# A change to a kernel

A Trainium2 kernel in raw Bass. Each change is traced through the code before it is run; then its result is given, and at the end why.

## The inputs

From the reference program:

~~~python
kernel_name = 'mk_conv_attn_hybrid_d2_conv_nchw256_r2_1ec99b'
~~~

The reference program's inputs, by name, type and shape:

~~~text
x: float32 [32, 128, 32, 32]
L0_conv_Wq: float32 [128, 128]
L0_conv_bq: float32 [128]
L0_conv_Wk: float32 [128, 128]
L0_conv_bk: float32 [128]
L0_conv_Wv: float32 [128, 128]
L0_conv_bv: float32 [128]
L1_attn_in_proj_w: float32 [2, 512, 128]
L1_attn_conv_w: float32 [2, 256, 4]
L1_attn_conv_b: float32 [2, 256]
L1_attn_x_proj_w: float32 [2, 48, 256]
L1_attn_dt_proj_w: float32 [2, 256, 16]
L1_attn_dt_proj_b: float32 [2, 256]
L1_attn_A_log: float32 [2, 256, 16]
L1_attn_Dp: float32 [2, 256]
L1_attn_out_proj_w: float32 [2, 128, 256]
L1_attn_ln_g: float32 [128]
L1_attn_ln_b: float32 [128]
L1_attn_w1: float32 [256, 128]
L1_attn_b1: float32 [256]
L1_attn_w2: float32 [128, 256]
L1_attn_b2: float32 [128]
L1_ffn_attention_mask: float32 [8, 1, 1, 2048]
L1_ffn_wr: float32 [128, 1]
L1_ffn_br: float32 [1]
L1_ffn_w1: float32 [128, 512]
L1_ffn_b1: float32 [512]
L1_ffn_w2: float32 [512, 128]
L1_ffn_b2: float32 [128]
~~~

## The kernel

This version passes the check below. Parts that the changes do not touch are left out, as marked.

~~~python
import concourse.bass as bass
from concourse import mybir
from contextlib import ExitStack
import numpy as np
def conv_attn_mamba_mod_kernel(nc, I, out):
    fp32 = mybir.dt.float32
    bf16 = mybir.dt.bfloat16
    ALU = mybir.AluOpType
    ACT = mybir.ActivationFunctionType
    AX = mybir.AxisListType
    B, C, T = I["x"].shape
    P = 128
    NB = T // P
    BANK = 512
    NCH = T // BANK
    QB = BANK // P
# ... lines 17 to 20 left out
    HM = I["w1"].shape[1] // P
    HF = I["f_w1"].shape[1] // P
# ... lines 23 to 26 left out
    SLOPE = 0.01
# ... lines 28 to 37 left out
    DB, YA, Y, X = 0, 2, 4, 6
    def each(h):
        return tuple(2 * DS * k + h for k in range(QUARTERS))
    AT_YT = each(3)
    AT_SKIP = each(4)
    STEP_GATE = tuple((DS * k + 2, DS * k + 3) for k in range(QUARTERS))
    AT_CONV = ((5, 6, 7, 8, 10, 11, 12, 13),) + tuple(
        tuple(2 * DS * k + h for h in (5, 6, 7, 8, 9, 10, 11, 12)) for k in range(1, QUARTERS))
# ... lines 46 to 54 left out
    AT_DT = (21, 53, 87, 117)
    AT_DTCUT = (22, 54, 88, 118)
    AT_DTEXP = (22, 54, 88, 118)
    AT_DTMAX = (24, 56, 90, 120)
    AT_U = (25, 57, 91, 121)
    AT_UT = (26, 58, 92, 122)
    AT_UKEEP = (27, 59, 93, 123)
    STEP_CSTORE = (9, 25, 42, 57)
    AT_XT, AT_XTOK = 1, 2
    AT_Q, AT_QKEEP = 3, 4
    AT_K, AT_KKEEP = 7, 8
    AT_V, AT_VKEEP = 11, 12
    AT_S = tuple(14 + 6 * i for i in range(8))
    AT_MAX = tuple(15 + 6 * i for i in range(8))
    AT_EXP = tuple(15 + 6 * i for i in range(8))
    AT_PT = tuple(16 + 6 * i for i in range(8))
# ... lines 71 to 76 stand in the diff
    LN_APPLY = {0: (66, 67), 1: (26, 28), 2: (84, 85)}
    LN_TURN = {0: 83, 1: 64, 2: 88}
    LN_KEEP = {0: 84, 1: 65, 2: 89}
    STEP_MT = (5, 6)
    STEP_B2 = (9, 11)
    STEP_T1OLD = 7
    AT_W1 = (66, 69)
    AT_HID1 = (67, 70)
    AT_LEAKY = (68, 71)
    AT_W2 = (73, 75)
    AT_T2 = 77
    STEP_BASE = (43, 45)
    AT_W, AT_WKEEP = 91, 92
    AT_WTURN, AT_WCOL = 93, 94
    AT_RANK = tuple(96 + 2 * j for j in range(8))
    AT_WK = 112
    AT_HID = (96, 98, 101, 103)
    AT_GELU = (97, 99, 102, 104)
    AT_FFN = (106, 108, 109, 110)
    AT_T3 = (112, 113)
    AT_OUT, AT_OUTKEEP = 117, 118
    STEP_STORE = 59
    def due(slots, g):
        return [part for part, at in enumerate(slots) if at == g]
    ctx = ExitStack()
    with ctx:
        def sb(name, shape, dtype=fp32):
            return ctx.enter_context(nc.sbuf_tensor(name, shape, dtype))
        turn_sems = []
        def sem(name):
            s = ctx.enter_context(nc.semaphore(name))
            turn_sems.append(s)
            return s
        ident = sb("ident", [P, P])
        below = sb("below", [P, P])
        ones_row = sb("ones_row", [1, P])
# ... lines 113 to 129 left out
        w1 = sb("w1", [C, HM * P])
        b1 = sb("b1", [P, HM])
        w2 = sb("w2", [P, HM, C])
# ... lines 133 to 136 left out
        f_w1 = sb("f_w1", [C, HF * P])
        f_b1 = sb("f_b1", [P, HF])
        f_w2 = sb("f_w2", [P, HF, C])
        f_b2 = sb("f_b2", [1, C])
        minus_half = sb("minus_half", [P, NB])
        x_in = sb("x_in", [C, T])
        q = sb("q", [C, T])
        k_all = sb("k_all", [C, T])
        v_tok = sb("v_tok", [P, NB, C])
        x_tok = sb("x_tok", [P, NB, C])
        probs = sb("probs", [P, T])
        probs_t = sb("probs_t", [P, NB, P])
        nmax = sb("nmax", [P, NB])
        rowsum = sb("rowsum", [P, NB])
        rinv = sb("rinv", [P, NB])
        t1 = sb("t1", [P, NB, C])
        t1_old = sb("t1_old", [P, NB, C])
        stats = sb("stats", [P, 3, NB, 6])
        mean_var = sb("mean_var", [P, 3, NB, 2])
        var_eps = sb("var_eps", [P, 3, NB])
        rstd = sb("rstd", [P, 3, NB])
        shift = sb("shift", [P, 3, NB])
# ... lines 159 to 164 left out
        u_tok = sb("u_tok", [P, 2, QB, DI])
        b_tok = sb("b_tok", [P, 2, QB, DS])
        ub = sb("ub", [P, 2, QB, DI])
# ... lines 168 to 171 left out
        y_tok = sb("y_tok", [P, QB, DI])
        m_sum = sb("m_sum", [P, NB, C])
        res = sb("res", [P, NB, C])
# ... lines 175 to 177 left out
        hid = sb("hid", [P, HF, T])
        compared = sb("compared", [P, 2, T], bf16)
        tied = sb("tied", [P, 2, P], bf16)
        heavier = sb("heavier", [P, 3, NB])
        w_col = sb("w_col", [P, NB])
        w_kept = sb("w_kept", [P, NB])
        def by_block(tile):
            return tile.rearrange("p (b c) -> p b c", c=C)
        m_normed, n2 = by_block(tile_a[:, :]), by_block(tile_a[:, :])
        n2c, out_s = tile_b[:, :], tile_b[:, :]
        h1 = hid[:, HM, :]
        in_cols = hid[:, 0:DIRS * DI // T + 1, :].rearrange("p a t -> p (a t)")[:, 0:DIRS * DI].rearrange(
            "p (r e) -> p r e", r=DIRS)
        ln_tile = {0: (t1, x_tok), 1: (m_sum, m_normed), 2: (res, n2)}
        c_rows = nc.dram_tensor("c_rows", [QUARTERS, DS, BANK], fp32).ap()
        ps = ctx.enter_context(nc.psum_tensor("ps", [P, 8, BANK], fp32))
        def banks(n):
            return ps[:, n:n + 2, :].rearrange("p b c -> p (b c)")
        def blocks(n):
            return by_block(banks(n))
        def cols(c):
            return slice(c * BANK, (c + 1) * BANK)
# ... lines 200 to 202 left out
        with nc.Block() as block:
            loads = [
                (wq[:], I["wq"]), (wk[:], I["wk"]), (wv[:], I["wv"]),
                (bq[:], I["bq"]), (bk[:], I["bk"]),
                (bv_rows[:], I["bv"].to_broadcast([P, C])),
                (in_cols, I["in_proj"][:, :, 0:DI].rearrange("r c e -> c r e")),
                (w_z[:], I["in_proj"][:, :, DI:2 * DI].rearrange("r c e -> c r e")),
                (w_conv[:].rearrange("p r k e -> p (r k e)"), I["conv_rows"].to_broadcast([P, DIRS * KCONV * DI])),
# ... lines 211 to 215 left out
                (w1[:], I["w1"]), (b1[:], I["b1"]), (w2[:], I["w2"]), (b2_rows[:], I["b2"].to_broadcast([P, C])),
                (wr[:], I["wr"]), (br[:], I["br"].to_broadcast([P, 1])),
                (f_w1[:], I["f_w1"]), (f_b1[:], I["f_b1"]), (f_w2[:], I["f_w2"]), (f_b2[:], I["f_b2"]),
# ... lines 219 to 229 left out
            def _(pool):
                pool.memset(ident[:], 0.0).then_inc(zeroed, 1)
                pool.memset(below[:], 1.0).then_inc(zeroed, 1)
                pool.memset(ones_row[:], 1.0)
# ... lines 234 to 242 left out
            def _(act):
                act.wait_ge(loaded, 16 * len(loads))
                act.activation(a_neg[:], a_neg[:], ACT.Exp).then_inc(setup_exp, 1)
            @block.vector
            def _(dve):
                dve.wait_ge(loaded, 16 * len(loads))
                dve.tensor_scalar(bq[:], bq[:], SCALE, None, ALU.mult)
                dve.tensor_copy(wr_cols[:], wr[:].to_broadcast([C, P]))
                for r in range(DIRS):
                    for tap in range(KCONV):
                        dve.tensor_tensor(w_conv[:, r, tap, :], w_conv[:, r, tap, :], in_cols[:, r, :], ALU.mult)
                dve.wait_ge(setup_exp, 1)
                dve.tensor_scalar(a_neg[:], a_neg[:], -1.0, None, ALU.mult)
        x_loaded, stored = sem("x_loaded"), sem("stored")
        xt_made, xt_kept = sem("xt_made"), sem("xt_kept")
        q_made, k_made, v_made = sem("q_made"), sem("k_made"), sem("v_made")
        q_kept, k_kept, v_kept = sem("q_kept"), sem("k_kept"), sem("v_kept")
        scores_made, max_made, probs_made = sem("scores_made"), sem("max_made"), sem("probs_made")
        probs_turned, probs_kept = sem("probs_turned"), sem("probs_kept")
        attn_made, rinv_made, t1_made = sem("attn_made"), sem("rinv_made"), sem("t1_made")
        t1_moved = sem("t1_moved")
        ln_stats = [sem(f"ln_stats{n}") for n in range(3)]
        ln_var = [sem(f"ln_var{n}") for n in range(3)]
        ln_eps = [sem(f"ln_eps{n}") for n in range(3)]
        ln_rstd = [sem(f"ln_rstd{n}") for n in range(3)]
        ln_made = [sem(f"ln_made{n}") for n in range(3)]
        ln_turned = [sem(f"ln_turned{n}") for n in range(3)]
        ln_kept = [sem(f"ln_kept{n}") for n in range(3)]
        xc_made, xc_kept = sem("xc_made"), sem("xc_kept")
        rows_made, rows_kept, c_stored = sem("rows_made"), sem("rows_kept"), sem("c_stored")
        b_made, b_kept = sem("b_made"), sem("b_kept")
        dt_made, dt_cut, dt_log, dt_kept = sem("dt_made"), sem("dt_cut"), sem("dt_log"), sem("dt_kept")
        dt_exp = sem("dt_exp")
        u_made, u_turned, u_kept = sem("u_made"), sem("u_turned"), sem("u_kept")
        z_made, z_kept = sem("z_made"), sem("z_kept")
        y_turned, y_skip, y_gated = sem("y_turned"), sem("y_skip"), sem("y_gated")
        m_made, m_kept = sem("m_made"), sem("m_kept")
        ub_made, ub_made_pool = sem("ub_made"), sem("ub_made_pool")
        dbx_made, da_made, h_made = sem("dbx_made"), sem("da_made"), sem("h_made")
        c_loaded = [sem(f"c_loaded{n}") for n in range(RING)]
        g_made, y_made, y_kept = sem("g_made"), sem("y_made"), sem("y_kept")
        mt_made, b2_added = sem("mt_made"), sem("b2_added")
        hid1_made, hid1_kept, hid1_leaky = sem("hid1_made"), sem("hid1_kept"), sem("hid1_leaky")
        mlp_made, t2_made, base_made = sem("mlp_made"), sem("t2_made"), sem("base_made")
        w_made, w_row_kept, w_turned, w_col_kept = (sem(n) for n in ("w_made", "w_row_kept", "w_turned", "w_col_kept"))
        counted, summed, w_kept_made = sem("counted"), sem("summed"), sem("w_kept_made")
        hid2_made, hid2_kept, ffn_made, t3_made = (sem(n) for n in ("hid2_made", "hid2_kept", "ffn_made", "t3_made"))
        out_turned, out_kept = sem("out_turned"), sem("out_kept")
        def split(n):
            k, s = divmod(n, DS)
# ... lines 293 to 301 stand in the diff
                return per * closed.index(k) + amount
            def gates(k, per, amount):
                return per * k + amount
            after = ALL + LEAD if nxt else ALL
            with nc.Block() as block:
                @block.sync
                def _(sp):
                    def load_c(n):
                        k, s = divmod(n, DS)
                        if s == 0 and n:
                            sp.wait_ge(c_stored, prep(k - 1, 16, 16))
                        if now and (n >= RING or last and n == RING - 1):
                            sp.wait_ge(g_made, n - RING + 1 + left)
                        sp.dma_start(c_all[:, n % RING, :], c_rows[k % QUARTERS, s:s + 1, :].to_broadcast([P, BANK])
                                     ).then_inc(c_loaded[n % RING], 16)
                    def aside(step):
                        for k in due(STEP_CSTORE, step):
# ... lines 319 to 321 left out
                        if step == STEP_T1OLD and now:
                            if last:
                                sp.wait_ge(mt_made, 2)
                            sp.dma_start(t1_old[:], t1[:]).then_inc(t1_moved, 16)
# ... lines 326 to 330 left out
                    for step in range(ALL):
                        aside(step)
                        if step == 0 and now:
# ... lines 334 to 337 left out
                    if nxt and not now:
                        for n in range(AHEAD):
                            load_c(ALL + n)
                    if now:
                        sp.wait_ge(t1_moved, 16)
                    for n in range(RING if now else AHEAD if nxt else 0):
                        sp.wait_ge(c_loaded[n], 16 * (1 if not now else ALL // RING - (n < AHEAD and not nxt)))
# ... lines 345 to 347 left out
                def _(pe):
                    def mm(o, a, b, first=True, last=True):
                        return nc.tensor.matmul(o, a, b, start=first, stop=last)
                    def flip(o, src):
                        return nc.tensor.transpose(o, src, ident[:])
                    def add_flip(o, src, first, last):
                        return nc.tensor.matmul(o, src, ident[:], start=first, stop=last, is_transpose=True)
                    def turn_ub(n, half):
                        if half == 0 and now:
# ... lines 357 to 359 left out
                        elif half == 0:
                            pe.wait_ge(ub_made, n - ALL + 1)
                            pe.wait_ge(ub_made_pool, n - ALL + 1)
                        if now:
                            pe.wait_ge(h_made, NH * (n - 1) + half + 1)
                        for b in range(QB):
                            t = flip(ps[:, DB + half, b * P:(b + 1) * P], ub[:, n % 2, b, half * P:(half + 1) * P])
                        t.then_inc(dbx_made, 1)
                    def add_y(n):
# ... lines 369 to 372 left out
                        for b in range(QB):
                            for half in range(NH):
                                t = add_flip(banks(YA)[:, b * DI + half * P:b * DI + (half + 1) * P],
# ... lines 376 to 384 left out
                    def gate(k):
                        r, c = divmod(k, NCH)
                        for half in range(NH):
# ... lines 388 to 391 left out
                            t = mm(ps[:, Y + half, :], w_z[:, r, half * P:(half + 1) * P], tokens(r, PAD, c))
                        t.then_inc(z_made, 1)
                    def turn_blocks(src, bank):
                        for i in range(NB):
                            t = flip(banks(bank)[:, i * P:(i + 1) * P], src[:, i, :])
                        return t
                    def turn_y(k):
# ... lines 399 to 401 left out
                        for half in range(NH):
                            for b in range(QB):
                                t = flip(ps[:, Y + half, b * P:(b + 1) * P], y_tok[:, b, half * P:(half + 1) * P])
                        t.then_inc(y_turned, 1)
                    def project(k):
# ... lines 407 to 410 left out
                        elif k and k in prepared:
                            pe.wait_ge(z_kept, gates(k if k < QUARTERS - 2 else k + 1, NH, NH))
                        for b in range(QB):
                            for half in range(NH):
                                t = mm(ps[:, Y + 1, b * C:(b + 1) * C], xc[:, slot, half, b * P:(b + 1) * P],
# ... lines 416 to 422 left out
                    def prepare(at, k):
                        r, c = divmod((k + 1) % QUARTERS, NCH)
                        slot = (k + 1) % QUARTERS
                        for part in due(AT_CONV[k], at):
# ... lines 427 to 433 left out
                            t = mm(ps[:, Y + half, :], w_conv[:, r, tap, half * P:(half + 1) * P], tokens(r, tap, c),
# ... lines 435 to 437 left out
                        if at == AT_ROWS[k]:
# ... lines 439 to 441 left out
                            for half in range(NH):
                                t = mm(ps[0:XROWS, Y, :], w_rows[:, r, half, :], xc[:, slot, half, :],
                                       half == 0, half == NH - 1)
                            t.then_inc(rows_made, 1)
                        if at == AT_B[k]:
# ... lines 447 to 449 left out
                            elif k < QUARTERS - 1:
                                pe.wait_ge(z_kept, gates(k, NH, NH))
                            for b in range(QB):
                                t = nc.tensor.transpose(ps[:, Y + 1, b * QUAD:(b + 1) * QUAD],
                                                        rows[0:QUAD, b * P:(b + 1) * P], ident[0:QUAD, 0:QUAD])
                            t.then_inc(b_made, 1)
                        if at == AT_DT[k]:
                            pe.wait_ge(rows_kept, prep(k, 1, 1))
                            for half in range(NH):
# ... lines 459 to 461 left out
                                mm(ps[:, Y + half, :], w_dt[at_row, r, :], rows[at_row, :]).then_inc(dt_made, 1)
                        if at == AT_UT[k]:
                            pe.wait_ge(u_made, prep(k, 1, 1))
                            for b in range(QB):
                                for half in range(NH):
                                    t = flip(banks(Y)[:, b * DI + half * P:b * DI + (half + 1) * P],
                                             u[:, half, b * P:(b + 1) * P])
                            t.then_inc(u_turned, 1)
                    def finish_last(at):
                        if at == LN_TURN[1]:
                            pe.wait_ge(ln_made[1], NB)
                            if nxt:
                                pe.wait_ge(t1_made, NB)
                            turn_blocks(m_normed, X).then_inc(ln_turned[1], 1)
                        for o in due(AT_W1, at):
                            if o == 0:
                                pe.wait_ge(ln_kept[1], 1)
                            else:
                                pe.wait_ge(hid1_kept, o)
                            for c in range(NCH):
                                t = mm(ps[:, X + c, :], w1[:, o * P:(o + 1) * P], h1[:, cols(c)])
                            t.then_inc(hid1_made, 1)
                        for part in due(AT_W2, at):
                            pe.wait_ge(hid1_leaky, HM)
                            for b in range(QB):
                                i = QB * part + b
                                for o in range(HM):
                                    t = mm(ps[:, X + part, b * C:(b + 1) * C], hid[:, o, i * P:(i + 1) * P], w2[:, o, :],
                                           o == 0, o == HM - 1)
                            t.then_inc(mlp_made, 1)
                        if at == LN_TURN[2]:
                            pe.wait_ge(ln_made[2], NB)
                            pe.wait_ge(ln_kept[0] if nxt else t2_made, 1)
                            turn_blocks(n2, X).then_inc(ln_turned[2], 1)
                        if at == AT_W:
                            pe.wait_ge(ln_kept[2], 1)
                            for c in range(NCH):
                                t = mm(ps[:, X + c, :], wr_cols[:], n2c[:, cols(c)])
                            t.then_inc(w_made, 1)
                        if at == AT_WTURN:
                            pe.wait_ge(w_row_kept, 1)
                            for i in range(NB):
                                t = nc.tensor.transpose(ps[:, X, i:i + 1], w_row[0:1, i * P:(i + 1) * P],
                                                        ident[0:1, 0:1])
                            t.then_inc(w_turned, 1)
                        for o in due(AT_HID, at):
                            if o == 0:
                                pe.wait_ge(w_col_kept, 1)
                            else:
                                pe.wait_ge(hid2_kept, o)
                            for c in range(NCH):
                                t = mm(ps[:, X + c, :], f_w1[:, o * P:(o + 1) * P], n2c[:, cols(c)])
                            t.then_inc(hid2_made, 1)
# ... lines 515 to 525 stand in the diff
                            turn_blocks(res, X).then_inc(out_turned, 1)
                    def attend_next(at):
                        if at == AT_XT:
                            pe.wait_ge(x_loaded, 16)
                            for i in range(NB):
                                t = flip(banks(X)[:, i * C:(i + 1) * C], x_in[:, i * P:(i + 1) * P])
                            t.then_inc(xt_made, 1)
                        if at == AT_Q:
                            pe.wait_ge(xt_kept, 1)
                            for c in range(NCH):
                                t = mm(ps[:, X + c, :], wq[:], x_in[:, cols(c)])
                            t.then_inc(q_made, 1)
                        if at == AT_K:
                            pe.wait_ge(q_kept, 1)
                            for c in range(NCH):
                                t = mm(ps[:, X + c, :], wk[:], x_in[:, cols(c)])
                            t.then_inc(k_made, 1)
                        if at == AT_V:
                            pe.wait_ge(k_kept, 1)
# ... lines 545 to 567 stand in the diff
                            if now:
                                pe.wait_ge(z_kept, gates(QUARTERS - 1, NH, NH))
                            if last:
                                pe.wait_ge(t2_made, 1)
                            turn_blocks(x_tok, X).then_inc(ln_turned[0], 1)
                    def aside(at):
                        for k in closed:
                            close(at, k)
                        for k in prepared:
                            prepare(at, k)
                        if now:
                            for k in due(AT_Z, at):
                                gate(k)
                        if nxt:
                            attend_next(at)
                        if last:
                            finish_last(at)
                    if last and not now:
# ... lines 586 to 595 left out
                    if not now:
# ... lines 597 to 602 left out
                def _(act):
# ... lines 604 to 608 left out
                    def decay(n, half):
# ... lines 610 to 612 left out
                        if now:
                            act.wait_ge(h_made, NH * (n - 2) + half + 1)
                        exp_tables()
                        act.activation(da[:, n % 2, half, :], dt[:, slot, half, :], ACT.Exp,
                                       scale=a_neg[:, r, half, s:s + 1]).then_inc(da_made, 1)
                    def scale_u(n):
# ... lines 619 to 622 left out
                        if now and n > LEAD:
                            act.wait_ge(dbx_made, NH * (n - 2))
                        for b in range(QB - 1):
# ... lines 626 to 628 left out
                    def normalize(at, n):
                        src, dst = ln_tile[n]
                        for part in due(LN_APPLY[n], at):
# ... lines 632 to 634 left out
                            for i in range(QB * part, QB * (part + 1)):
                                act.activation(dst[:, i, :], src[:, i, :], ACT.Identity, bias=shift[:, n, i:i + 1],
                                               scale=rstd[:, n, i:i + 1]).then_inc(ln_made[n], 1)
                    def prepare(at, k):
                        r, slot, side = (k + 1) % QUARTERS // NCH, (k + 1) % QUARTERS, (k + 1) % 2
                        if at == AT_XC[k]:
                            if k == QUARTERS - 2 and last:
                                act.wait_ge(m_made, closing(0, 1, 1))
                            if k == QUARTERS - 1 and now:
                                act.wait_ge(m_made, closing(1, 1, 1))
                            other_tables[0] = True
                            for half in range(NH):
                                act.wait_ge(xc_made, prep(k, NH, half + 1))
                                act.activation(xc[:, slot, half, :], ps[:, Y + half, :], ACT.Silu,
                                               bias=conv_b[:, r, half:half + 1]).then_inc(xc_kept, 1)
                        if at == AT_ROWKEEP[k]:
                            act.wait_ge(rows_made, prep(k, 1, 1))
                            if k and now:
                                act.wait_ge(dt_made, prep(k - 1, NH, NH))
                                act.wait_ge(c_stored, prep(k - 1, 16, 16))
                            act.activation(rows[:], ps[0:XROWS, Y, :], ACT.Copy).then_inc(rows_kept, 1)
                        if at == AT_DTEXP[k]:
                            exp_tables()
                            act.wait_ge(dt_cut, prep(k, NH, NH))
                            act.activation(dt[:, side, :, :], dt[:, side, :, :], ACT.Exp).then_inc(dt_exp, 1)
                            act.wait_ge(dt_exp, prep(k, 1, 1))
                            act.activation(dt[:, side, :, :], dt[:, side, :, :], ACT.Ln, bias=1.0).then_inc(dt_log, 1)
                    def finish_last(at):
                        normalize(at, 1)
                        if at == LN_KEEP[1]:
                            act.wait_ge(ln_turned[1], 1)
                            act.activation(h1, banks(X), ACT.Identity, bias=ln_b[:], scale=ln_g[:]
                                           ).then_inc(ln_kept[1], 1)
                        for o in due(AT_HID1, at):
                            act.wait_ge(hid1_made, o + 1)
                            act.activation(hid[:, o, :], banks(X), ACT.Identity, bias=b1[:, o:o + 1]
                                           ).then_inc(hid1_kept, 1)
                        normalize(at, 2)
                        if at == LN_KEEP[2]:
                            act.wait_ge(ln_turned[2], 1)
                            act.activation(n2c, banks(X), ACT.Copy).then_inc(ln_kept[2], 1)
                        if at == AT_WKEEP:
                            act.wait_ge(w_made, 1)
                            act.activation(w_row[:], banks(X), ACT.Identity, bias=br[:]).then_inc(w_row_kept, 1)
                        for o in due(AT_GELU, at):
                            act.wait_ge(hid2_made, o + 1)
                            if o == 0:
                                act.wait_ge(mlp_made, 2)
                            other_tables[0] = True
                            act.activation(hid[:, o, :], banks(X), ACT.Gelu_apprx_tanh, bias=f_b1[:, o:o + 1]
                                           ).then_inc(hid2_kept, 1)
                        if at == AT_OUTKEEP:
                            act.wait_ge(out_turned, 1)
                            act.wait_ge(hid2_made, HF)
                            act.activation(out_s, banks(X), ACT.Copy).then_inc(out_kept, 1)
                    def attend_next(at):
                        if at == AT_QKEEP:
                            act.wait_ge(q_made, 1)
                            act.activation(q[:], banks(X), ACT.Identity, bias=bq[:], scale=SCALE).then_inc(q_kept, 1)
                        if at == AT_KKEEP:
                            act.wait_ge(k_made, 1)
                            act.activation(k_all[:], banks(X), ACT.Identity, bias=bk[:]).then_inc(k_kept, 1)
# ... lines 697 to 708 stand in the diff
                            act.wait_ge(ln_turned[0], 1)
                            act.activation(x_pad[:, PAD:PAD + T], banks(X), ACT.Copy).then_inc(ln_kept[0], 1)
                    def aside(at):
                        for k in prepared:
                            prepare(at, k)
                        if now:
                            for k in due(AT_ZKEEP, at):
                                if k == QUARTERS - 1 or last and k % NCH == 1:
                                    act.wait_ge(y_gated, closing((k - 1) % QUARTERS, NH, NH))
                                if k == QUARTERS - 2:
                                    act.wait_ge(y_gated, closing(k - 1, NH, NH))
                                act.wait_ge(z_made, gates(k, 1, 1))
                                other_tables[0] = True
                                for half in range(NH):
                                    act.activation(sz[:, k % NCH, half, :], ps[:, Y + half, :], ACT.Silu
# ... lines 724 to 736 left out
                    if not now:
# ... lines 738 to 745 left out
                def _(pool):
                    def scale_u(n):
# ... lines 748 to 751 left out
                        if now and n > LEAD:
                            pool.wait_ge(dbx_made, NH * (n - 2))
                        pool.tensor_scalar(ub[:, n % 2, QB - 1, :], u_tok[:, slot, QB - 1, :],
                                           b_tok[:, slot, QB - 1, s:s + 1], 1.0, ALU.mult, ALU.mult
                                           ).then_inc(ub_made_pool, 1)
                    def times_c(n):
# ... lines 758 to 765 left out
                        pool.tensor_tensor(g[:, n % 2, :, :], h[:, n % 2, :, at:at + BANK],
                                           c_all[:, n % RING, :].unsqueeze(1).to_broadcast([P, NH, BANK]), ALU.mult
                                           ).then_inc(g_made, 1)
                    def inverse_deviation(n):
                        pool.wait_ge(ln_var[n], NB)
                        pool.tensor_scalar(var_eps[:, n, :], mean_var[:, n, :, 1], EPS, None, ALU.add
                                           ).then_inc(ln_eps[n], 1)
                        pool.tensor_scalar(shift[:, n, :], mean_var[:, n, :, 0], -1.0, None, ALU.mult
# ... lines 774 to 777 left out
                        pool.tensor_tensor(shift[:, n, :], shift[:, n, :], rstd[:, n, :], ALU.mult).then_inc(ln_rstd[n], 1)
                    def half_sum(o, a, b, part):
                        some = slice(QB * part, QB * (part + 1))
                        return pool.tensor_tensor(o[:, some, :], a[:, some, :], b[:, some, :], ALU.add)
                    def aside(step):
                        for k in closed:
                            slot = (k - 1) % QUARTERS
                            for half in due(STEP_GATE[k], step):
# ... lines 786 to 788 left out
                                pool.tensor_tensor(xc[:, slot, half, :], xc[:, slot, half, :], sz[:, slot % NCH, half, :],
                                                   ALU.mult).then_inc(y_gated, 1)
                        if last:
                            for part in due(STEP_MT, step):
# ... lines 793 to 795 left out
                            for part in due(STEP_B2, step):
                                pool.wait_ge(mt_made, part + 1)
                                some = slice(QB * part, QB * (part + 1))
                                pool.tensor_tensor(res[:, some, :], res[:, some, :],
                                                   b2_rows[:].unsqueeze(1).to_broadcast([P, QB, C]), ALU.add
# ... lines 801 to 804 left out
                            for part in due(STEP_BASE, step):
                                pool.wait_ge(ln_made[2], NB)
# ... lines 807 to 817 left out
                    if not now:
# ... lines 819 to 824 left out
                def _(dve):
                    def scan(n, half):
# ... lines 827 to 839 left out
                        dve.tensor_tensor_scan(h[:, n % 2, half, at:at + BANK], da[:, n % 2, half, :],
                                               ps[:, DB + half, :], before, ALU.mult, ALU.add).then_inc(h_made, 1)
                    def keep_y(k):
# ... lines 843 to 845 left out
                        dve.tensor_copy(y_tok[:].rearrange("p b d -> p (b d)"), banks(YA)).then_inc(y_kept, 1)
                    def layer_norm(at, n):
                        src = ln_tile[n][0]
                        for part in due(LN_STATS[n], at):
                            if n == 0:
                                dve.wait_ge(t1_made, QB * (part + 1))
# ... lines 852 to 855 left out
                            for i in range(QB * part, QB * (part + 1)):
                                dve.bn_stats(stats[:, n, i, :], src[:, i, :]).then_inc(ln_stats[n], 1)
                        for part in due(LN_AGGR[n], at):
                            for i in range(QB * part, QB * (part + 1)):
                                dve.wait_ge(ln_stats[n], i + 1)
                                dve.bn_aggr(mean_var[:, n, i, :], stats[:, n, i, :]).then_inc(ln_var[n], 1)
                    def close(at, k):
                        slot = (k - 1) % QUARTERS
                        r, c = divmod(slot, NCH)
                        if at == AT_SKIP[k]:
                            dve.wait_ge(y_turned, closing(k, 1, 1))
                            for half in range(NH):
                                dve.scalar_tensor_tensor(xc[:, slot, half, :], xc[:, slot, half, :],
                                                         d_skip[:, r, half:half + 1], ps[:, Y + half, :],
                                                         ALU.mult, ALU.add).then_inc(y_skip, 1)
                        if at == AT_MKEEP[k]:
                            dve.wait_ge(m_made, closing(k, 1, 1))
                            some = slice(QB * c, QB * (c + 1))
                            if r == 0 and last:
                                dve.wait_ge(ln_made[1], NB)
# ... lines 876 to 878 left out
                            if r == 0:
                                dve.tensor_copy(m_sum[:, some, :], by_block(ps[:, Y + 1, :])).then_inc(m_kept, 1)
                            else:
                                dve.tensor_tensor(m_sum[:, some, :], by_block(ps[:, Y + 1, :]), m_sum[:, some, :], ALU.add
                                                  ).then_inc(m_kept, 1)
                    def prepare(at, k):
                        r, slot, side = (k + 1) % QUARTERS // NCH, (k + 1) % QUARTERS, (k + 1) % 2
                        done = DS * k - LEAD if now and k else 0
                        if at == AT_BKEEP[k]:
# ... lines 888 to 891 left out
                            dve.tensor_copy(b_tok[:, side, :, :], ps[:, Y + 1, 0:QB * QUAD].rearrange(
                                "p (b s) -> p b s", s=QUAD)[:, :, DR:DR + DS]).then_inc(b_kept, 1)
                        if at == AT_DTCUT[k]:
                            if done:
                                dve.wait_ge(da_made, NH * done)
                            for half in range(NH):
                                dve.wait_ge(dt_made, prep(k, NH, half + 1))
                                dve.tensor_scalar(dt[:, side, half, :], ps[:, Y + half, :], b_dt[:, r, half:half + 1],
                                                  EXP_MAX, ALU.add, ALU.min).then_inc(dt_cut, 1)
                        if at == AT_DTMAX[k]:
                            dve.wait_ge(dt_log, prep(k, 1, 1))
                            for half in range(NH):
                                dve.scalar_tensor_tensor(dt[:, side, half, :], ps[:, Y + half, :],
                                                         b_dt[:, r, half:half + 1], dt[:, side, half, :],
                                                         ALU.add, ALU.max).then_inc(dt_kept, 1)
                        if at == AT_U[k]:
                            dve.wait_ge(dt_kept, prep(k, NH, NH))
                            if k and now:
                                dve.wait_ge(u_turned, prep(k - 1, 1, 1))
                            dve.tensor_tensor(u[:], dt[:, side, :, :], xc[:, slot, :, :], ALU.mult).then_inc(u_made, 1)
                        if at == AT_UKEEP[k]:
                            dve.wait_ge(u_turned, prep(k, 1, 1))
                            dve.tensor_copy(u_tok[:, side, :, :].rearrange("p b d -> p (b d)"), banks(Y)
                                            ).then_inc(u_kept, 1)
                    def finish_last(at):
                        layer_norm(at, 1)
                        for o in due(AT_LEAKY, at):
                            dve.wait_ge(hid1_kept, o + 1)
                            dve.scalar_tensor_tensor(hid[:, o, :], hid[:, o, :], SLOPE, hid[:, o, :],
                                                     ALU.mult, ALU.max).then_inc(hid1_leaky, 1)
                        if at == AT_T2:
                            dve.wait_ge(b2_added, 2)
                            dve.wait_ge(mlp_made, 2)
                            dve.tensor_tensor(res[:], blocks(X), res[:], ALU.add).then_inc(t2_made, 1)
                        layer_norm(at, 2)
                        if at == AT_WCOL:
                            dve.wait_ge(w_turned, 1)
                            dve.tensor_copy(w_col[:], ps[:, X, 0:NB]).then_inc(w_col_kept, 1)
                        for j in due(AT_RANK, at):
                            mine, before, rest = slice(j * P, (j + 1) * P), slice(0, j * P), slice(j * P, T)
                            if j == 0:
                                dve.wait_ge(w_col_kept, 1)
                                dve.wait_ge(w_row_kept, 1)
                            if j >= 2:
                                dve.wait_ge(counted, 3 * (j - 1) - 1)
                            if j:
                                dve.tensor_scalar(compared[:, j % 2, before], w_row[:, before], w_col[:, j:j + 1], None,
                                                  ALU.is_ge, ALU.add, accum_out=heavier[:, 0, j:j + 1]).then_inc(counted, 1)
                            dve.tensor_scalar(compared[:, j % 2, rest], w_row[:, rest], w_col[:, j:j + 1], None,
                                              ALU.is_gt, ALU.add, accum_out=heavier[:, 1, j:j + 1]).then_inc(counted, 1)
                            dve.scalar_tensor_tensor(tied[:, j % 2, :], w_row[:, mine], w_col[:, j:j + 1], below[:],
                                                     ALU.is_equal, ALU.mult, accum_out=heavier[:, 2, j:j + 1]
                                                     ).then_inc(counted, 1)
                        if at == AT_WK:
                            dve.wait_ge(counted, 3 * NB - 1)
# ... lines 947 to 949 left out
                            dve.tensor_tensor(heavier[:, 2, :], heavier[:, 1, :], heavier[:, 2, :], ALU.add
                                              ).then_inc(summed, 1)
                            dve.wait_ge(summed, 2)
                            dve.scalar_tensor_tensor(w_kept[:], heavier[:, 2, :], float(KEPT), w_col[:], ALU.is_lt, ALU.mult
                                                     ).then_inc(w_kept_made, 1)
                        for part in due(AT_T3, at):
                            if part == 0:
                                dve.wait_ge(w_kept_made, 1)
                            dve.wait_ge(base_made, part + 1)
                            dve.wait_ge(ffn_made, 2 * (part + 1))
                            for i in range(QB * part, QB * (part + 1)):
                                dve.scalar_tensor_tensor(res[:, i, :], blocks(X)[:, i, :], w_kept[:, i:i + 1],
                                                         res[:, i, :], ALU.mult, ALU.add).then_inc(t3_made, 1)
                    def attend_next(at):
                        if at == AT_XTOK:
# ... lines 965 to 988 stand in the diff
                        for k in closed:
                            close(at, k)
                        for k in prepared:
                            prepare(at, k)
                        if nxt:
                            attend_next(at)
                        if last:
                            finish_last(at)
                    for n in range(end_step):
                        scan(n, 0)
                        if n % DS == 1 and (n > DS or last):
                            keep_y(n // DS - 1)
                        aside(2 * n)
                        scan(n, 1)
                        aside(2 * n + 1)
                    if last and not now:
                        keep_y(-1)
                    if not now:
# ... lines 1007 to 1010 left out
        turn(-1, last=False, now=False, nxt=True)
        turn(0, last=False, now=True, nxt=True)
        with nc.Fori(1, B - 1) as image:
            turn(image, last=True, now=True, nxt=True)
        turn(B - 1, last=True, now=True, nxt=False)
        turn(B, last=True, now=False, nxt=False)
def kernel(**inputs):
# ... lines 1018 to 1021 left out
    P = 128
# ... lines 1023 to 1025 left out
    B, C, H, W = x.shape
# ... lines 1027 to 1029 left out
    laid = {
# ... lines 1031 to 1044 left out
        "w1": m["w1"].T, "b1": columns(m["b1"]),
        "w2": columns(m["w2"]).transpose(0, 2, 1), "b2": m["b2"].reshape(1, C),
        "wr": f["wr"].reshape(C, 1), "br": f["br"].reshape(1, 1),
        "f_w1": f["w1"], "f_b1": columns(f["b1"]),
        "f_w2": columns(f["w2"].T).transpose(0, 2, 1), "f_b2": f["b2"].reshape(1, C),
# ... lines 1050 to 1062 left out
~~~

## The check

Each version is built for the chip and then run in the instruction-level simulator with its race detector on. The run must end, and the outputs must be finite and agree with the reference within bounds. A version can fail by a data race, a semaphore race, a deadlock, NaN or inf, wrong values, a read of memory that it has not written, or a refusal by the build. The simulator fills memory that was never written with NaN and refuses most reads of bytes that still belong to an earlier tile.

## Change 1, to the kernel above

~~~diff
--- before.py
+++ after.py
@@ -71,6 +71,13 @@
     AT_PTKEEP = tuple(17 + 6 * i for i in range(8))
     AT_PV = tuple(18 + 6 * i for i in range(8))
     AT_T1 = tuple(19 + 6 * i for i in range(8))
+    FIRST_S = tuple(12 + 5 * i for i in range(8))
+    FIRST_MAX = tuple(13 + 5 * i for i in range(8))
+    FIRST_EXP = tuple(13 + 5 * i for i in range(8))
+    FIRST_PT = tuple(17 + 5 * i for i in range(8))
+    FIRST_PTKEEP = tuple(18 + 5 * i for i in range(8))
+    FIRST_PV = tuple(18 + 5 * i for i in range(8))
+    FIRST_T1 = tuple(19 + 5 * i for i in range(8))
     LN_STATS = {0: (40, 62), 1: (2, 11), 2: (79, 79)}
     LN_AGGR = {0: (41, 63), 1: (3, 12), 2: (80, 80)}
     STEP_LN = {0: 32, 1: 12, 2: 41}
@@ -293,9 +300,14 @@
             return k % QUARTERS // NCH, k % NCH, k % 2, s
         def turn(image, last, now, nxt):
             prepared = [k for k in range(QUARTERS) if (now if k < QUARTERS - 1 else nxt)]
+            at_s, at_max, at_exp = (AT_S, AT_MAX, AT_EXP) if now else (FIRST_S, FIRST_MAX, FIRST_EXP)
+            at_pt, at_ptkeep, at_pv, at_t1 = ((AT_PT, AT_PTKEEP, AT_PV, AT_T1) if now else
+                                              (FIRST_PT, FIRST_PTKEEP, FIRST_PV, FIRST_T1))
             closed = [k for k in range(QUARTERS) if (now if k else last)]
             end_step = ALL if now else 0
             left = 1 if last else 0
+            def att(i):
+                return Y if i % 2 and not now else X
             def prep(k, per, amount):
                 return per * prepared.index(k) + amount
             def closing(k, per, amount):
@@ -515,11 +527,13 @@
                         for pair in due(AT_FFN, at):
                             if pair == 0:
                                 pe.wait_ge(hid2_kept, HF)
+                            if pair % 2 == 0:
+                                mm(by_block(ps[:, X + pair // 2, :]), ones_row[:],
+                                   f_b2[:].unsqueeze(1).to_broadcast([1, QB, C]), True, False)
                             for i in (2 * pair, 2 * pair + 1):
                                 for o in range(HF):
-                                    mm(banks(X)[:, i * C:(i + 1) * C], hid[:, o, i * P:(i + 1) * P], f_w2[:, o, :],
-                                       o == 0, False)
-                                t = mm(banks(X)[:, i * C:(i + 1) * C], ones_row[:], f_b2[:], False, True)
+                                    t = mm(banks(X)[:, i * C:(i + 1) * C], hid[:, o, i * P:(i + 1) * P], f_w2[:, o, :],
+                                           False, i % QB == QB - 1 and o == HF - 1)
                             t.then_inc(ffn_made, 1)
                         if at == AT_OUT:
                             pe.wait_ge(t3_made, NB)
@@ -545,23 +559,23 @@
                             for i in range(NB):
                                 t = mm(banks(X)[:, i * C:(i + 1) * C], x_in[:, i * P:(i + 1) * P], wv[:])
                             t.then_inc(v_made, 1)
-                        for i in due(AT_S, at):
+                        for i in due(at_s, at):
                             if i == 0:
                                 pe.wait_ge(v_kept, 1)
-                            else:
-                                pe.wait_ge(t1_made, i)
+                            elif now or i > 1:
+                                pe.wait_ge(t1_made, i if now else i - 1)
                             for c in range(NCH):
-                                t = mm(ps[:, X + c, :], q[:, i * P:(i + 1) * P], k_all[:, cols(c)])
+                                t = mm(ps[:, att(i) + c, :], q[:, i * P:(i + 1) * P], k_all[:, cols(c)])
                             t.then_inc(scores_made, 1)
-                        for i in due(AT_PT, at):
+                        for i in due(at_pt, at):
                             pe.wait_ge(probs_made, i + 1)
                             for b in range(NB):
-                                t = flip(banks(X)[:, b * P:(b + 1) * P], probs[:, b * P:(b + 1) * P])
+                                t = flip(banks(att(i))[:, b * P:(b + 1) * P], probs[:, b * P:(b + 1) * P])
                             t.then_inc(probs_turned, 1)
-                        for i in due(AT_PV, at):
+                        for i in due(at_pv, at):
                             pe.wait_ge(probs_kept, i + 1)
                             for b in range(NB):
-                                t = mm(ps[:, X, 0:C], probs_t[:, b, :], v_tok[:, b, :], b == 0, b == NB - 1)
+                                t = mm(ps[:, att(i), 0:C], probs_t[:, b, :], v_tok[:, b, :], b == 0, b == NB - 1)
                             t.then_inc(attn_made, 1)
                         if at == LN_TURN[0]:
                             pe.wait_ge(ln_made[0], NB)
@@ -697,12 +711,12 @@
                         if at == AT_VKEEP:
                             act.wait_ge(v_made, 1)
                             act.activation(v_tok[:], blocks(X), ACT.Copy).then_inc(v_kept, 1)
-                        for i in due(AT_EXP, at):
+                        for i in due(at_exp, at):
                             exp_tables()
                             act.wait_ge(max_made, i + 1)
                             if i:
                                 act.wait_ge(probs_turned, i)
-                            act.activation(probs[:], banks(X), ACT.Exp, bias=nmax[:, i:i + 1],
+                            act.activation(probs[:], banks(att(i)), ACT.Exp, bias=nmax[:, i:i + 1],
                                            accum_out=rowsum[:, i:i + 1]).then_inc(probs_made, 1)
                         normalize(at, 0)
                         if at == LN_KEEP[0]:
@@ -965,24 +979,24 @@
                             dve.wait_ge(xt_made, 1)
                             dve.tensor_tensor(x_tok[:], blocks(X), bv_rows[:].unsqueeze(1).to_broadcast([P, NB, C]),
                                               ALU.add).then_inc(xt_kept, 1)
-                        for i in due(AT_MAX, at):
+                        for i in due(at_max, at):
                             dve.wait_ge(scores_made, i + 1)
-                            dve.tensor_reduce(nmax[:, i:i + 1], banks(X), AX.X, ALU.max, negate=True
+                            dve.tensor_reduce(nmax[:, i:i + 1], banks(att(i)), AX.X, ALU.max, negate=True
                                               ).then_inc(max_made, 1)
-                        for i in due(AT_PTKEEP, at):
+                        for i in due(at_ptkeep, at):
                             dve.wait_ge(probs_turned, i + 1)
                             if i:
                                 dve.wait_ge(attn_made, i)
-                            dve.tensor_copy(probs_t[:], blocks(X)).then_inc(probs_kept, 1)
+                            dve.tensor_copy(probs_t[:], blocks(att(i))).then_inc(probs_kept, 1)
                             dve.reciprocal(rinv[:, i:i + 1], rowsum[:, i:i + 1]).then_inc(rinv_made, 1)
-                        for i in due(AT_T1, at):
+                        for i in due(at_t1, at):
                             if i == 0:
                                 dve.wait_ge(xt_kept, 1)
                                 if now:
                                     dve.wait_ge(t1_moved, 16)
                             dve.wait_ge(rinv_made, i + 1)
                             dve.wait_ge(attn_made, i + 1)
-                            dve.scalar_tensor_tensor(t1[:, i, :], ps[:, X, 0:C], rinv[:, i:i + 1], x_tok[:, i, :],
+                            dve.scalar_tensor_tensor(t1[:, i, :], ps[:, att(i), 0:C], rinv[:, i:i + 1], x_tok[:, i, :],
                                                      ALU.mult, ALU.add).then_inc(t1_made, 1)
                         layer_norm(at, 0)
                     def aside(at):
~~~

### Trace

1. The hunks, in diff order.
 - FIRST_* tables: new positions for attention, S 12..47, MAX/EXP 13..48, PT 17..52, PTKEEP/PV 18..53, T1 19..54, all with step 5.
 - `turn`: `at_*` picks AT_* when `now`, else FIRST_*. `att(i)` gives Y (banks 4, 5) for odd i when not `now`, else X (banks 6, 7).
 - FFN on PE: `f_b2` is written once per bank as a 512-column matmul with start. The block matmuls then all accumulate, and stop comes only on the last of each bank.
 - PE attention: `att(i)` in S, PT and PV. The wait on `t1_made` becomes i-1 when not `now`, and none at i=1.
 - ACT EXP reads `banks(att(i))`.
 - DVE MAX, PTKEEP and T1 read `att(i)`.

2. Which turns use FIRST_*? `nxt` and not `now` holds only in `turn(-1, ...)`. In turns 0 to B-1, `now` is true: `att` returns X, the tables are AT_*, and `elif now or i > 1` with `i if now` gives the old wait `t1_made >= i` for every i from 1. Those attention paths are unchanged.

3. Program order in turn -1, first trips. PE: 12 S0 (waits `v_kept` 1), 17 S1 then PT0 (S stands above PT in the body), 18 PV0, 22 S2 then PT1, 23 PV1. ACT: 12 VKEEP, 13 EXP0, 18 EXP1, 23 EXP2. DVE: 13 MAX0, 18 MAX1 then PTKEEP0, 19 T1(0), 23 MAX2 then PTKEEP1, 24 T1(1).

4. Can this order lock up? MAX0 needs `scores_made` 1, from S0. EXP0 needs `max_made` 1. S1 waits for nothing, so PE reaches PT0, which needs `probs_made` 1 from EXP0. MAX1 needs `scores_made` 2, from S1, ahead of PT0. PTKEEP0 needs `probs_turned` 1, from PT0. PV0 needs `probs_kept` 1, T1(0) needs `attn_made` 1, and S2 needs `t1_made` 1 from T1(0). EXP1 needs `max_made` 2 and `probs_turned` 1, both already issued. PT1 needs `probs_made` 2. No instruction waits for a later one on a blocked queue.
 - Middle trip, i=4: S4 at 32 waits `t1_made` 3, from T1(2) at DVE 29. Ahead of T1(2), PTKEEP2 at 28 needs PT2 at PE 27, and T1(2) needs PV2 at PE 28. All precede PE 32.
 - Last: S7 at 47 waits `t1_made` 6, from T1(5) at 44. PT7 at 52 needs EXP7 at 48, which needs MAX7 at 48 and `probs_turned` 7 from PT6 at PE 47. T1(7) at 54 needs PV7 at PE 53. The chain ends.

5. Does a write to a score bank overtake a reader? S(i) for i >= 2 overwrites the pair used by i-2. `t1_made >= i-1` means T1(0)..T1(i-2) have completed. T1(i-2) waited on `attn_made`, which follows PTKEEP(i-2), PT(i-2), EXP(i-2) and MAX(i-2) through their semaphores. For S2 the value is 1 and T1(0) has read bank 6. For S7 the value is 6 and T1(5) has read bank 4. The off-by-one suspicion closes: i-1, not i-2, is the count that includes index i-2.

6. S1 writes banks 4 and 5 with no wait. Is anyone on them? In turn -1, `closed` is empty and `prepared` is [3]. The quarter spacing in `each` is 2*DS, and AT_DT = (21, 53, 87, 117) places quarter 3 in the last part of the turn: with DS = 16, AT_CONV[3] starts at 101. The gates need `now`. The printed setup computations on DVE and ACT are on SBUF tiles. Nothing printed uses Y before S1.

7. Can the conv of `prepare` k=3 overwrite Y while T1(7) reads bank 4? PE at LN_TURN[0] = 83 waits `ln_made[0]` NB. Those come from ACT after the deviation, which waits `ln_var` NB in `inverse_deviation`, and the statistics part 1 waits `t1_made` 8. PE is therefore past every T1 at 83, before 101. The left-out conv waits are not needed for this.

8. Single-buffered SBUF tiles. `probs`: EXP(i) waits `probs_turned` i, so PT(i-1) has finished reading. `probs_t`: PTKEEP(i) waits `attn_made` i, so PV(i-1) is done. PT(i) overwrites `att(i)` after `probs_made` i+1, hence after EXP(i), and after MAX(i) through `max_made`. PV(i) overwrites `att(i)` columns 0..127 after `probs_kept` i+1, hence after PTKEEP(i) read them. `nmax`, `rowsum` and `rinv` have separate columns. `rinv_made` is waited before its use in T1.

9. Bank collisions. With S1 filling 4/5 while DVE and ACT read 6/7, the banks differ. The Trainium skill's PSUM page makes the hazard per bank and quadrant, so different banks are clean. Within one parity MAX then EXP on the same banks are ordered by `max_made`, and T1 against the next S of that parity by step 5.

10. LayerNorm at DVE 40 waits `t1_made` 4, with T1(3) at 34. At 62 it waits 8, with T1(7) at 54. Both producers are earlier in the same queue. The new positions keep them earlier.

11. FFN. Pair 0 waits `hid2_kept` HF before the new matmul, so the last GELU read of banks 6 and 7 is over. The bias matmul: stationary `ones_row` [1, 128], moving `f_b2` [1, 4, 128] with a zero step, output [128, 4, 128] in one 2 KiB bank, 512 fp32. That is within the limit, and both operands start at partition 0 in SBUF. `ones_row` is memset and `f_b2` is loaded in the setup block.
 - Pair 0 starts bank 6, with blocks 0 and 1. Pair 1 has blocks 2 and 3 and no start. Pair 2 (`pair // 2` = 1) starts bank 7, with blocks 4 and 5. Pair 3 has 6 and 7.
 - The start clears the bits of the whole bank and sets them on all 512 columns. Each later matmul without start therefore adds, as the PSUM page states. Each column gets the bias plus all HF products. The sum is the old one in another order.

12. Does another group break in between pairs at 106 and 110? The last HID is at 103, OUT is at 117, and attention ends before LN_KEEP[0] = 84. Bank 7's start does not reach bank 6. T3 part 0 waits `ffn_made` 2, which is pair 1, where block 3 with o = HF-1 carries stop. Part 1 waits 4, after block 7's stop. DVE may read bank 6 while PE fills bank 7, which are different banks. The stop sits only on block 3's columns while T3 reads blocks 0 to 3. The page says stop has no hardware effect, and the bank's group is closed by then. A per-column stop check is the small doubt left.

13. Names and semaphores. `att` closes over `now`, `X` and `Y`, all defined. `t` is assigned in the inner FFN loop before `t.then_inc(ffn_made, 1)`, so the increments stay one per pair. Each changed wait still has a single incrementing engine.

14. Weighing. The riskiest new access is S(i) writing the bank pair of i-2, and `pe.wait_ge(t1_made, i if now else i - 1)` closes it. The Y reuse is closed by the `ln_made[0]` wait at 83, and the bias-first group by the whole-bank start. No fault was found, so the forecast is a pass.

Verdict before the run: it passes the check (chance of passing: 90 in 100).

### Result

The version passed the check. It also gave the right result on a Trainium2 chip.

## Why change 1 passed

A near version deadlocked:

~~~text
DeadlockException: Deadlock detected!
simulate(): machine quiescent with 52 timeline(s) still parked — deadlock:
  core 0 I-136: parked on SemWait { wait: SyncWait { sync_type: semaphore, id: 146, ant_name: Some("rows_kept"), wait_mode: sem_ge_imm, wait_value: Some(1), wait_reg: None }, receive_overhead_ns: 0 }
  core 0 I-255: parked on SemWait { wait: SyncWait { sync_type: semaphore, id: 120, ant_name: Some("t1_made"), wait_mode: sem_ge_imm, wait_value: Some(4), wait_reg: None }, receive_overhead_ns: 29 }
[cut]
~~~

From that version to this one (the hunks that bear on the fault; 5 others are left out):

~~~diff
--- before.py
+++ after.py
@@ -72,11 +72,11 @@
     AT_PV = tuple(18 + 6 * i for i in range(8))
     AT_T1 = tuple(19 + 6 * i for i in range(8))
-    FIRST_S = tuple(14 + 6 * i for i in range(8))
-    FIRST_MAX = tuple(15 + 6 * i for i in range(8))
-    FIRST_EXP = tuple(15 + 6 * i for i in range(8))
-    FIRST_PT = tuple(21 + 6 * i for i in range(8))
-    FIRST_PTKEEP = tuple(22 + 6 * i for i in range(8))
-    FIRST_PV = tuple(23 + 6 * i for i in range(8))
-    FIRST_T1 = tuple(24 + 6 * i for i in range(8))
+    FIRST_S = tuple(12 + 5 * i for i in range(8))
+    FIRST_MAX = tuple(13 + 5 * i for i in range(8))
+    FIRST_EXP = tuple(13 + 5 * i for i in range(8))
+    FIRST_PT = tuple(17 + 5 * i for i in range(8))
+    FIRST_PTKEEP = tuple(18 + 5 * i for i in range(8))
+    FIRST_PV = tuple(18 + 5 * i for i in range(8))
+    FIRST_T1 = tuple(19 + 5 * i for i in range(8))
     LN_STATS = {0: (40, 62), 1: (2, 11), 2: (79, 79)}
     LN_AGGR = {0: (41, 63), 1: (3, 12), 2: (80, 80)}
~~~

The easiest place to break is DVE's queue in `turn(-1, ...)`, the only turn that uses the FIRST_* tables. `layer_norm(at, 0)` is traced after the attention work. Its part 0 at `LN_STATS[0]` = 40 runs `dve.wait_ge(t1_made, QB * (part + 1))`, so it needs 4, and part 1 at 62 needs 8. Only DVE's own T1 instructions increment `t1_made`. The rule, from the code: T1(3) must stand at 40 or earlier and T1(7) at 62 or earlier in DVE's order.

`FIRST_T1 = tuple(19 + 5 * i for i in range(8))` gives T1(3) at 34 and T1(7) at 54, so both waits can be met.

The near version had `24 + 6 * i`. T1(2) stood at 36 and T1(3) at 42, behind the wait at 40. The count stopped at 3 while DVE waited for 4. T1(7) at 66 would also have missed 62.

The message shows I-255 parked on `t1_made` with value 4. It names no engine. It is likely DVE's statistics wait, or PE's S5, which also waits for 4 in consequence. The `rows_kept` wait of I-136 is likely downstream.

Bank reuse holds separately: `pe.wait_ge(t1_made, i if now else i - 1)` lets S(i) start only after T1(i-2).

The trace in hindsight. The forecast was right. Step 10 decided it: 4 needs T1(3) at 34 before 40, and 8 needs T1(7) at 54 before 62. Step 14 ranked the bank reuse of step 5 as riskiest, while the near run broke on the order covered by step 10. Step 6 leaned on DS = 16, whose defining line is left out, and step 7 on left-out lines of `normalize`. The pass settles step 12's doubt about a stop on block 3 only, for the simulator, and the chip run gave right results with it.

To carry over. When a new schedule table moves producers on an in-order queue, compare each producer's position with every wait for its count on that same queue, including waits in tables left unchanged, such as `LN_STATS[0]` against `FIRST_T1`.
